# A change to a kernel

A Trainium2 kernel in Tile. Each change is traced through the code before it is run; then its result is given, and at the end why.

## The inputs

From the reference program:

~~~python
kernel_name = 'mk_decoder_postln_d4_seqx_r8_d1dc69'
~~~

The reference program's inputs, by name, type and shape:

~~~text
x: float32 [8, 128, 128]
ctx_1024: float32 [8, 128, 128]
mask_Bx1xSxS2_bk1: bool [8, 1, 128, 128]
L0_attn_Wk: float32 [128, 128]
L0_attn_Wv: float32 [128, 128]
L0_attn_Wr: float32 [128, 128]
L0_attn_time_decay: float32 [128]
L0_attn_time_first: float32 [128]
L0_xattn_gamma_media: float32 [128]
L0_xattn_beta_media: float32 [128]
L0_xattn_gamma_lat: float32 [128]
L0_xattn_beta_lat: float32 [128]
L0_xattn_Wq: float32 [128, 1024]
L0_xattn_bq: float32 [1024]
L0_xattn_Wkv: float32 [128, 2048]
L0_xattn_bkv: float32 [2048]
L0_xattn_Wo: float32 [1024, 128]
L0_xattn_bo: float32 [128]
L0_ffn_router_w: float32 [8, 128]
L0_ffn_w13: float32 [8, 128, 512]
L0_ffn_w2: float32 [8, 256, 128]
L1_attn_rot_w: float32 [3, 128]
L1_attn_scale: float32 [1]
L1_attn_bias: float32 []
L1_xattn_Wq: float32 [128, 128]
L1_xattn_bq: float32 [128]
L1_xattn_Wk: float32 [128, 128]
L1_xattn_bk: float32 [128]
L1_xattn_Wv: float32 [128, 128]
L1_xattn_bv: float32 [128]
L1_xattn_Wo: float32 [128, 128]
L1_xattn_bo: float32 [128]
L1_ffn_w_gate: float32 [384, 128]
L1_ffn_w_up: float32 [384, 128]
L1_ffn_w_down: float32 [128, 384]
L2_attn_mix_k: float32 [1, 1, 128]
L2_attn_mix_v: float32 [1, 1, 128]
L2_attn_mix_r: float32 [1, 1, 128]
L2_attn_W_key: float32 [128, 128]
L2_attn_W_value: float32 [128, 128]
L2_attn_W_receptance: float32 [128, 128]
L2_attn_W_output: float32 [128, 128]
L2_attn_time_decay: float32 [16]
L2_attn_time_first: float32 [16]
L2_xattn_wq: float32 [128, 128]
L2_xattn_bq: float32 [128]
L2_xattn_wk: float32 [128, 128]
L2_xattn_bk: float32 [128]
L2_xattn_wv: float32 [128, 128]
L2_xattn_bv: float32 [128]
L2_xattn_wo: float32 [128, 128]
L2_xattn_bo: float32 [128]
L2_ffn_ln1_w: float32 [128]
L2_ffn_ln2_w: float32 [128]
L2_ffn_wq: float32 [128, 128]
L2_ffn_wk: float32 [128, 64]
L2_ffn_wv: float32 [128, 64]
L2_ffn_wo: float32 [128, 128]
L2_ffn_router_w: float32 [128, 8]
L2_ffn_w_gate: float32 [8, 128, 448]
L2_ffn_w_up: float32 [8, 128, 448]
L2_ffn_w_down: float32 [8, 448, 128]
L3_attn_A_log: float32 [64]
L3_attn_WB: float32 [64, 128]
L3_attn_WC: float32 [128, 64]
L3_attn_D: float32 [128]
L3_attn_Wg: float32 [64, 128]
L3_attn_bg: float32 [64]
L3_attn_Wout: float32 [128, 128]
L3_attn_bout: float32 [128]
L3_attn_gamma: float32 [128]
L3_attn_beta: float32 [128]
L3_ffn_router_w: float32 [160, 128]
L3_ffn_expert_bias: float32 [160]
L3_ffn_w_gate: float32 [160, 64, 128]
L3_ffn_w_down: float32 [160, 128, 64]
L3_ffn_w_gate_shared: float32 [64, 128]
L3_ffn_w_down_shared: float32 [128, 64]
~~~

## The kernel

This version passes the check below. Parts that the changes do not touch are left out, as marked.

~~~python
from contextlib import ExitStack
import numpy as np
import concourse.bass as bass
import concourse.tile as tile
from concourse import bass_isa, mybir
from concourse._compat import with_exitstack
F32 = mybir.dt.float32
BF16 = mybir.dt.bfloat16
U8 = mybir.dt.uint8
U32 = mybir.dt.uint32
I32 = mybir.dt.int32
AF = mybir.ActivationFunctionType
ALU = mybir.AluOpType
AX = mybir.AxisListType
PSUM = bass.MemoryType.PSUM
DRAM = bass.MemoryType.DRAM
P = 128
B = 8
T = 128
D = 128
NT = B * T
NH = 16
HD = 8
FMAX = float(np.finfo(np.float32).max)
FMIN = float(np.finfo(np.float32).tiny)
ROUND = 12582912.0
MASKED = -3.0e38
SCALE0 = float(np.float32(P ** -0.5))
RSQRT8 = float(np.float32(1.0) / np.sqrt(np.float32(8.0)))
CONST = {}
_at = 0
for _name, _n in (
    ("ident", 128),
# ... lines 34 to 41 left out
    ("tidx", 128),
    ("ones", 128),
    ("below", 80),
    ("index", 1),
# ... lines 46 to 85 left out
for _name, _n in (
# ... lines 87 to 97 left out
    ("ebias", 160),
# ... lines 99 to 112 left out
for _name, _n in (
# ... lines 114 to 116 left out
    ("wb3", 64),
    ("wg3", 64),
    ("wc3", 128),
    ("rw3", 160),
    ("wgs", 64),
    ("wds", 128),
):
    MISC[_name] = (_at, _at + _n)
    _at += _n
NMISC = _at
E0, I0 = 8, 256
E2, M2 = 8, 448
CH8 = 4
LAG8 = 12
# ... lines 131 to 136 stand in the diff
def tile_decoder(
    ctx: ExitStack,
    tc: tile.TileContext,
    x_nat: bass.AP,
    x_T: bass.AP,
    ctx_nat: bass.AP,
    ctx_T: bass.AP,
    mask: bass.AP,
    consts: bass.AP,
    vecs: bass.AP,
    rows: bass.AP,
    squares: bass.AP,
    misc: bass.AP,
    w_q0: bass.AP,
    w_kv0: bass.AP,
    w_o0: bass.AP,
    w_moe0: bass.AP,
    w_quant: bass.AP,
    w_moe2: bass.AP,
    w_moe3: bass.AP,
    out: bass.AP,
):
    nc = tc.nc
    const = ctx.enter_context(tc.tile_pool(name="const", bufs=1))
    state = ctx.enter_context(tc.tile_pool(name="state", bufs=2))
    work = ctx.enter_context(tc.tile_pool(name="work", bufs=3))
# ... lines 163 to 168 stand in the diff
    def two_pools():
        nonlocal ps_mm, ps_sc
        ps_mm = banks.enter_context(tc.tile_pool(name="ps_mm", bufs=2, space=PSUM))
        ps_sc = banks.enter_context(tc.tile_pool(name="ps_sc", bufs=2, space=PSUM))
    ps_mm = ps_sc = None
    two_pools()
    dram = ctx.enter_context(tc.tile_pool(name="dram", bufs=1, space=DRAM))
    xT0 = state.tile([P, NT], F32, tag="xT", name="xT_in")
    nc.sync.dma_start(out=xT0, in_=x_T)
    sq_sb = const.tile([P, len(SQUARE), D], F32, name="sq_sb")
    nc.sync.dma_start(out=sq_sb[:, 0:3], in_=squares[:, 0:3])
    vec_sb = const.tile([P, NVEC], F32, name="vec_sb")
    nc.scalar.dma_start(out=vec_sb, in_=vecs)
    x0 = state.tile([P, B, D], F32, tag="x", name="x_in")
    nc.scalar.dma_start(out=x0, in_=x_nat)
    const_sb = const.tile([P, NCONST], F32, name="const_sb")
    nc.scalar.dma_start(out=const_sb, in_=consts)
    ctx_sb = const.tile([P, B, D], F32, name="ctx_sb")
    nc.sync.dma_start(out=ctx_sb, in_=ctx_nat)
    wq0_sb = stream.tile([P, 8, P], F32, tag="w", name="wq0_sb")
    nc.sync.dma_start(out=wq0_sb, in_=w_q0)
    wkv0_sb = stream.tile([P, 16, P], F32, tag="w", name="wkv0_sb")
    nc.sync.dma_start(out=wkv0_sb, in_=w_kv0)
    row_sb = const.tile([P, NROW], F32, name="row_sb")
    nc.scalar.dma_start(out=row_sb, in_=rows.partition_broadcast(P))
    wo0_sb = stream.tile([P, 8, D], F32, tag="w", name="wo0_sb")
    nc.sync.dma_start(out=wo0_sb, in_=w_o0)
    misc_sb = const.tile([P, NMISC], F32, name="misc_sb")
# ... lines 197 to 206 stand in the diff
        return const_sb[:, a:b]
    def vec(name, n=P, at=0, cols=1):
        a = VEC[name][0] + at
        return vec_sb[:n, a : a + cols]
    def row(name):
        a, b = ROW[name]
        return row_sb[:, a:b]
    def sq(name):
        return sq_sb[:, SQUARE.index(name), :]
    def msc(name, n=P):
# ... lines 217 to 223 stand in the diff
        return t
    eps5 = fill(1e-5, "eps5")
# ... lines 226 to 234 stand in the diff
    turn = [0]
    def copy(dst, src):
        turn[0] += 1
        if turn[0] % 2:
            nc.vector.tensor_copy(dst, src)
        else:
            nc.scalar.copy(dst, src)
    def mm(dst, lhsT, rhs, start=True, stop=True):
        nc.tensor.matmul(dst, lhsT, rhs, start=start, stop=stop)
    def half(ap, i):
        return ap[:, i * 512 : (i + 1) * 512]
    def tok(ap, b):
        return ap[:, b * T : (b + 1) * T]
    def spread(ap, n):
        return ap.unsqueeze(2).to_broadcast([ap.shape[0], ap.shape[1], n])
    def repeat(ap, n):
        return ap.unsqueeze(1).to_broadcast([ap.shape[0], n, ap.shape[1]])
    def project(lhsT, rhs, evac, m=P):
        for i in range(2):
            ps = ps_mm.tile([P, 512], F32, tag="mm", name="ps_proj")
            mm(ps[:m], lhsT, half(rhs, i))
            evac(i, ps[:m])
    def to_T(src, evac):
        ps = ps_tr.tile([P, 4, P], F32, tag="tr", name="ps_T")
        for i in range(4):
            nc.tensor.transpose(ps[:, i, :], src[:, i, :], ident)
        evac(ps)
    def root_inv(var, n, eps, tag):
# ... lines 263 to 265 left out
        nc.vector.reciprocal(r, sd)
        return r
    def normed(dst, src):
        mv = small.tile([P, 4, 2], F32, tag="ln_mv", name="ln_mv")
        for i in range(4):
            st = small.tile([P, 6], F32, tag="ln_st", name="ln_st")
            nc.vector.bn_stats(st, src[:, i, :])
            nc.vector.bn_aggr(mv[:, i, :], st)
        r = root_inv(mv[:, :, 1], 4, eps5, "ln")
        for i in range(4):
            nc.vector.tensor_scalar(
                dst[:, i, :], src[:, i, :], mv[:, i, 0:1], r[:, i : i + 1], ALU.subtract, ALU.mult
            )
    def rms_normed(dst, src):
        ms = small.tile([P, 4], F32, tag="rms_ms", name="rms_ms")
        for i in range(4):
            sqr = work.tile([P, D], F32, tag="rms_sq", name="rms_sq")
            nc.scalar.activation(sqr, src[:, i, :], AF.Square, accum_out=ms[:, i : i + 1])
# ... lines 284 to 286 left out
        for i in range(4):
            nc.vector.tensor_scalar_mul(dst[:, i, :], src[:, i, :], r[:, i : i + 1])
    def biased(x, name, biases=None):
        xb = work.tile([P, B, D], F32, tag="xb", name="xb", bufs=1)
        nc.gpsimd.tensor_tensor(xb, x, repeat(row(name) if biases is None else biases, B), ALU.add)
        return xb
    class Finish:
# ... lines 294 to 296 left out
            self.xT = None if last else state.tile([P, NT], F32, tag="xT", name="x_T")
        def norm(self, i, delta):
            part = slice(4 * i, 4 * i + 4)
            h = delta
            if self.resid is not None:
                h = work.tile([P, 4, D], F32, tag="fin_h", name="fin_h", bufs=2)
                nc.vector.tensor_tensor(h, delta, self.resid[:, part, :], ALU.add)
            normed(self.x[:, part, :], h)
            if self.last:
                nc.sync.dma_start(out=out[:, part, :], in_=self.x[:, part, :])
        def turn(self, i):
            if not self.last:
                to_T(
                    self.x[:, 4 * i : 4 * i + 4, :],
                    lambda ps: nc.scalar.copy(half(self.xT, i), ps.rearrange("p a b -> p (a b)")),
# ... lines 312 to 318 left out
    def mm_out(lhsT, rhs, i, n=P):
        ps = ps_out.tile([P, 4, D], F32, tag="out", name="ps_o")
        for j in range(4):
            mm(ps[:, j, :], tok(lhsT, 4 * i + j)[:n], rhs)
        return ps
    def softmax8(lg):
        mx = small.tile([P, B], F32, tag="g_mx", name="g_mx")
        nc.vector.tensor_reduce(mx, lg, AX.X, ALU.max)
        sh = small.tile([P, B, 8], F32, tag="g_sh", name="g_sh")
        nc.vector.tensor_tensor(sh, lg, spread(mx, 8), ALU.subtract)
# ... lines 329 to 331 left out
        nc.vector.tensor_reduce(sm, ex, AX.X, ALU.add)
        rs = small.tile([P, B], F32, tag="g_rs", name="g_rs")
        nc.vector.reciprocal(rs, sm)
        pr = small.tile([P, B, 8], F32, tag="g_pr", name="g_pr")
        nc.vector.tensor_tensor(pr, ex, spread(rs, 8), ALU.mult)
        return pr
    def top2(xt, rw, eps):
        lg = ps_out.tile([P, B, 8], F32, tag="out", name="ps_lg")
        for b in range(B):
            mm(lg[:, b, :], tok(xt, b), rw)
        pr = softmax8(lg)
        shape = [P, B, 8, 8]
        other = pr.unsqueeze(2).to_broadcast(shape)
        own = pr.unsqueeze(3).to_broadcast(shape)
        gt = work.tile(shape, F32, tag="g_gt", name="g_gt", bufs=1)
        nc.vector.tensor_tensor(gt, other, own, ALU.is_gt)
        eq = work.tile(shape, F32, tag="g_eq", name="g_eq", bufs=1)
        nc.vector.tensor_tensor(eq, other, own, ALU.is_equal)
        eqf = eq.rearrange("p b e j -> p b (e j)")
        nc.vector.tensor_tensor(eqf, eqf, repeat(cst("tri"), B), ALU.mult)
        nc.vector.tensor_tensor(gt, gt, eq, ALU.add)
        rank = small.tile([P, B, 8], F32, tag="g_rank", name="g_rank")
        nc.vector.tensor_reduce(rank, gt, AX.X, ALU.add)
        sel = small.tile([P, B, 8], F32, tag="g_sel", name="g_sel")
        nc.vector.scalar_tensor_tensor(sel, rank, 2.0, pr, ALU.is_lt, ALU.mult)
        sm = small.tile([P, B], F32, tag="g_sm", name="g_sm")
        nc.vector.tensor_reduce(sm, sel, AX.X, ALU.add)
# ... lines 359 to 361 left out
        nc.vector.reciprocal(rs, sm)
        w = small.tile([P, B, 8], F32, tag="g_w", name="g_w", bufs=1)
        nc.vector.tensor_tensor(w, sel, spread(rs, 8), ALU.mult)
        return w
    vaug = []
    def make_vaug():
        pool = before_l3.enter_context(tc.tile_pool(name="va", bufs=1))
        for j in range(4):
# ... lines 370 to 372 left out
            vaug.append(t)
    def attention16(pool, qT, kT, values, heads, hm, mask_of, done):
        oT = pool.tile([P, NT], F32, tag="at_oT", name="at_oT", bufs=1)
        banks.close()
        ps_s4 = banks.enter_context(tc.tile_pool(name="ps_s4", bufs=1, space=PSUM))
        ps, pT, avs, o, sh = {}, {}, {}, {}, {}
        def scores(b):
            kx = pool.tile([P, 4, T], F32, tag="kx", name="kx", bufs=2)
            nc.gpsimd.tensor_tensor(kx, repeat(tok(kT, b), 4), spread(cst(hm), T), ALU.mult)
            ps[b] = [ps_s4.tile([P, 2, 4, T], F32, tag=f"s4{k}", name="ps_s") for k in range(2)]
            mask = mask_of(b)
            if mask is not None:
                for g in range(4):
                    mm(ps[b][g // 2][:, g % 2], ident_bf, repeat(mask, 4), True, False)
            for g in range(4):
                rows = slice(32 * g, 32 * g + 32)
                mm(ps[b][g // 2][:, g % 2], tok(qT, b)[rows], kx[rows], mask is None, True)
        def shifted(b):
            sh[b] = [None, None]
            nmx = [None, None]
            for k in (1, 0):
# ... lines 394 to 396 left out
                nc.vector.tensor_reduce(nmx[k], flat, AX.X, ALU.max, negate=True)
# ... lines 398 to 402 left out
            nc.vector.tensor_tensor(
                sh[b][0].rearrange("p g i t -> p (g i) t"), flat, spread(nmx[0], T), ALU.add
            )
        def probs(b, g):
            p = pool.tile([P, 4, T], F32, tag="pT", name="at_pT", bufs=6)
            to_T(sh[b][g // 2][:, g % 2], lambda t: nc.scalar.activation(p, t, AF.Exp))
            pT[b, g] = p
        def outputs(b):
            av = ps_out.tile([P, 4, T], F32, tag="out", name="ps_av")
            for g in (2, 3, 0, 1):
                p = pT.pop((b, g))
# ... lines 414 to 417 left out
        def natural(b):
# ... lines 419 to 421 left out
            t = ps_out.tile([P, 4, P], F32, tag="out", name="ps_av")
            for i in range(4):
                nc.tensor.transpose(t[:, i, :], avs[b][:, i, :], ident)
            heads_of = t.rearrange("p g (i c) -> p (g i) c", c=32)
            nc.vector.reciprocal(rs, heads_of[:, :, HD])
            nc.vector.tensor_tensor(o[b // 4][:, b % 4], heads_of[:, :, 0:HD], spread(rs, HD), ALU.mult)
        def gathered(i):
            to_T(
                o[i].rearrange("p a h d -> p a (h d)"),
                lambda t: copy(half(oT, i), t.rearrange("p a b -> p (a b)")),
            )
        with tc.manual_schedule(engines={mybir.EngineType.PE}):
            scores(0)
            values(0)
            for b in range(B + 3):
# ... lines 437 to 444 left out
                if 1 < b <= B + 1:
                    natural(b - 2)
                if b < B:
                    probs(b, 2)
                    probs(b, 3)
                if b + 1 < B:
                    scores(b + 1)
                if b < B:
                    probs(b, 0)
                    probs(b, 1)
                if b in (5, 9):
                    gathered(b // 4 - 1)
                if b == 7:
                    done(0, oT, 1)
# ... lines 459 to 465 stand in the diff
        nc.vector.tensor_reduce(am, blocks, AX.X, ALU.max, apply_absolute_value=True)
        s = pool.tile([P, 36], F32, name="wq_s")
        nc.vector.tensor_scalar(s, am, 1.0 / 7.0, 1e-12, ALU.mult, ALU.max)
        r = pool.tile([P, 36], F32, name="wq_r")
        nc.vector.reciprocal(r, s)
        q = pool.tile([P, 36, 32], F32, name="wq_q")
        nc.vector.tensor_tensor(q, blocks, spread(r, 32), ALU.mult)
        nc.vector.tensor_scalar(q, q, ROUND, -ROUND, ALU.add, ALU.add)
        nc.vector.tensor_scalar(q, q, -8.0, 7.0, ALU.max, ALU.min)
        nc.vector.tensor_tensor(q, q, spread(s, 32), ALU.mult)
        qw = q.rearrange("p (a c) k -> p a (c k)", c=4)
        for g in range(3):
            ps = ps_tr.tile([P, 4, P], F32, tag="tr", name="ps_T")
            for i in range(3):
                nc.tensor.transpose(ps[:, i, :], qw[:, 3 * g + i, :], ident)
            copy(quantT[:, 3 * g : 3 * g + 3, :], ps[:, 0:3, :])
    def l0_attn(x, xT):
        with tc.tile_pool(name="l0a", bufs=1) as pool:
# ... lines 484 to 489 left out
            project(sq("L0r"), xT, lambda i, ps: nc.scalar.activation(half(r, i), ps, AF.Sigmoid))
            def scan(i, ps):
                for j in range(4):
                    nc.vector.tensor_tensor_scan(
                        tok(s, 4 * i + j),
                        nw.to_broadcast([P, T]),
                        tok(ps, j),
# ... lines 497 to 505 left out
    keep0 = early.enter_context(tc.tile_pool(name="l0k", bufs=1))
# ... lines 507 to 511 left out
    def fold_weights():
        with tc.tile_pool(name="l0p", bufs=1) as fold:
            for dst, lhs, rhs in ((qk0, wq0_sb, wkv0_sb), (vo0, wkv0_sb[:, 8:16], wo0_sb)):
                for g in range(2):
                    ps = ps_mm.tile([P, 4, P], F32, tag="mm", name="ps_w")
                    for j in range(4):
                        mm(ps[:, j, :], lhs[:, 4 * g + j, :], rhs[:, 4 * g + j, :])
                    if dst is qk0:
                        nc.scalar.activation(dst[:, 4 * g : 4 * g + 4, :], ps, AF.Copy, scale=SCALE0)
                    else:
                        nc.vector.tensor_copy(dst[:, 4 * g : 4 * g + 4, :], ps)
            both = tile_of(fold, "x0_bb", [P, 8])
            nc.vector.tensor_tensor(both, vec("bq0", cols=8), vec("bk0", cols=8), ALU.mult)
            ones = tile_of(fold, "x0_one", [P, P])
            nc.gpsimd.memset(ones, 1.0)
            ps = ps_sc.tile([P, 3, 8], F32, tag="sc", name="ps_b")
            for h in range(8):
                mm(ps[:, 0, h : h + 1], wkv0_sb[:, h, :], vec("bq0", at=h))
                mm(ps[:, 1, h : h + 1], wq0_sb[:, h, :], vec("bk0", at=h))
            mm(ps[:, 2, :], ones, both)
            nc.vector.tensor_scalar_mul(bias0, ps, SCALE0)
            ps = ps_out.tile([P, D], F32, tag="out", name="ps_r")
            for h in range(8):
                mm(ps, vec("bv0", at=h).to_broadcast([P, P]), wo0_sb[:, h, :], h == 0, h == 7)
            nc.vector.tensor_tensor(row0, ps, row("bo0"), ALU.add)
    def normed_side(side, src, names):
        for i in range(2):
            part = slice(4 * i, 4 * i + 4)
            n = work.tile([P, 4, D], F32, tag="x0_n", name="x0_n", bufs=2)
            normed(n, src[:, part, :])
            to_T(
                n,
                lambda ps: nc.vector.tensor_scalar(
                    kvT[:, part, side, :], ps, vec(names[0]), vec(names[1]), ALU.mult, ALU.add
                ),
            )
            nat = kv_nat[side][:, part, :]
            nc.gpsimd.tensor_tensor(nat, n, repeat(row(names[0]), 4), ALU.mult)
            nc.gpsimd.tensor_tensor(nat, nat, repeat(row(names[1]), 4), ALU.add)
    def l0_xattn(x, xT):
        normed_side(0, ctx_sb, ("g_media", "b_media"))
        fold_weights()
        xb = biased(x, None, row0)
        with tc.tile_pool(name="l0x", bufs=2) as pool:
            normed_side(1, x, ("g_lat", "b_lat"))
            cps = ps_out.tile([P, B, 8], F32, tag="out", name="ps_c")
# ... lines 558 to 560 left out
            nc.vector.tensor_tensor(cq, cps, repeat(bias0[:, 2, :], B), ALU.add)
            qs, pTs, oTs, sc, outs = {}, {}, {}, {}, {}
            f = Finish(xb)
            def queries(b):
                q = tile_of(pool, "x0_q", [P, 8, T], bufs=3)
                for g in range(2):
                    ps = ps_mm.tile([P, 4, T], F32, tag="mm", name="ps_q")
                    for j in range(4):
                        mm(ps[:, j, :], qk0[:, 4 * g + j, :], kvT[:, b, 1, :])
                    four = slice(4 * g, 4 * g + 4)
                    nc.vector.tensor_tensor(q[:, four, :], ps, spread(bias0[:, 0, four], T), ALU.add)
# ... lines 572 to 574 left out
                ps = ps_sc.tile([P, 2, 256], F32, tag="sc", name="ps_s")
# ... lines 576 to 578 left out
            def probs(u):
# ... lines 580 to 587 left out
                pr = tile_of(pool, "x0_p", [P, 2, 256], bufs=3)
# ... lines 589 to 597 left out
            def turned(u, pr):
                b, hp = divmod(u, 4)
                if hp == 0:
                    pTs[b] = tile_of(pool, "x0_pT", [P, 2, 8, T])
                to_T(
                    pr.rearrange("p j (s t) -> p (j s) t", s=2),
                    lambda t: copy(
                        pTs[b][:, :, 2 * hp : 2 * hp + 2, :].rearrange("p s j t -> p j s t"),
                        t.rearrange("p (j s) t -> p j s t", s=2),
                    ),
                )
            def gathered(b, g):
                if g == 0:
                    oTs[b] = tile_of(pool, "x0_oT", [P, 8, T])
                po = ps_mm.tile([P, 4, T], F32, tag="mm", name="ps_oT")
# ... lines 613 to 646 left out
    def experts8(pool, xt, acc, w, load, nk, ck):
        for e in range(8):
            gate, up, down = load(e)
            for i in range(2):
                hT = tile_of(pool, "e_h", [P, nk, 512])
                for c in range(nk):
                    pg = ps_mm.tile([P, 512], F32, tag="mm", name="ps_g")
                    mm(pg[:ck], gate[:, c * ck : (c + 1) * ck], half(xt, i))
                    pu = ps_sc.tile([P, 512], F32, tag="sc", name="ps_u")
# ... lines 656 to 659 left out
                po = ps_out.tile([P, 4, D], F32, tag="out", name="ps_o")
# ... lines 661 to 668 left out
    def packed8(pool, xt, rw, eps, weights, inter, name):
# ... lines 670 to 672 left out
        loaded, spans, hs, accs = {}, {}, {}, []
# ... lines 674 to 676 left out
                ps = ps_tr.tile([P, 4, P], F32, tag="tr", name="ps_T")
# ... lines 678 to 697 left out
        def up(k):
            c, i = divmod(k, 2)
            gate, up_, _ = chunk(c)
            pg = ps_mm.tile([P, 512], F32, tag="mm", name="ps_g")
            mm(pg, gate, half(xt, i))
            pu = ps_sc.tile([P, 512], F32, tag="sc", name="ps_u")
            mm(pu, up_, half(xt, i))
            g = tile_of(pool, "e_g", [P, 512], bufs=3)
            nc.scalar.activation(g, pg, AF.Silu)
            h = tile_of(pool, "e_h", [P, 512], bufs=LAG8 + 1)
            nc.vector.tensor_tensor(h, g, pu, ALU.mult)
            hs[k] = h
# ... lines 710 to 712 left out
        def down(k):
            c, i = divmod(k, 2)
            mm(acc[i], chunk(c)[2], hs.pop(k), c == 0, c == n - 1)
        with tc.manual_schedule(engines={mybir.EngineType.PE}):
            for k in range(2 * n + LAG8):
                if k == LAG8 - 3:
                    weights_out()
                if k == LAG8:
                    acc = [ps_out.tile([P, 512], F32, tag="out", name="ps_acc") for _ in range(2)]
# ... lines 722 to 731 left out
            ps = ps_tr.tile([P, 4, P], F32, tag="tr", name="ps_T")
# ... lines 733 to 736 left out
    def l0_ffn(x, xT):
        with tc.tile_pool(name="l0f", bufs=2) as pool:
            w = top2(xT, msc("rw0"), 1e-6)
            acc = tile_of(pool, "e_acc", [P, B, D], bufs=1)
# ... lines 741 to 751 left out
    def l1_attn(x, xT):
        with tc.tile_pool(name="l1a", bufs=2) as pool:
            def few(tag, n=3):
                return tile_of(pool, tag, [P, n], bufs=1)
            c_, s_ = vec("rot_c", cols=3), vec("rot_s", cols=3)
# ... lines 757 to 782 left out
            def delta(i):
                ps = ps_sc.tile([P, 4, T], F32, tag="sc", name="ps_s")
# ... lines 785 to 790 left out
                pr = tile_of(pool, "l1_p", [P, 4, T])
# ... lines 792 to 798 left out
                po = ps_out.tile([P, 4, D], F32, tag="out", name="ps_o")
# ... lines 800 to 814 left out
    def xattn16(x, xT, pre, bq, bk, bv, bo, mask_of):
        xb = biased(x, bo)
        with tc.tile_pool(name="xa" + pre, bufs=2) as pool:
# ... lines 818 to 847 left out
    def l1_ffn(x, xT):
        qmax = 32767.0
        with tc.tile_pool(name="l1f", bufs=1) as pool:
# ... lines 851 to 869 left out
            up, gate, sig = wide("q_up"), wide("q_gate"), wide("q_sig")
# ... lines 871 to 884 left out
            def delta(i):
                ps = ps_out.tile([P, 4, D], F32, tag="out", name="ps_o")
                for j in range(4):
                    for c in range(3):
                        at = c * NT + (4 * i + j) * T
# ... lines 890 to 892 left out
    def l2_attn(x, xT):
        with tc.tile_pool(name="l2a", bufs=1) as pool:
# ... lines 895 to 961 left out
    def l2_ffn(x, xT):
        with tc.tile_pool(name="l2x", bufs=1) as keep:
            x2 = tile_of(keep, "l2_x2", [P, B, D])
            def rms_T(pool, src, w, tag):
                dst = tile_of(pool, tag)
                for i in range(2):
                    n = tile_of(pool, "rms_n", [P, 4, D], bufs=2)
                    rms_normed(n, src[:, 4 * i : 4 * i + 4, :])
                    to_T(
                        n,
                        lambda ps: nc.scalar.activation(
                            half(dst, i), ps.rearrange("p a b -> p (a b)"), AF.Copy, scale=vec(w)
                        ),
                    )
                return dst
            with tc.tile_pool(name="l2at", bufs=1) as pool:
                hT = rms_T(pool, x, "ln1", "l2_hT")
                def turned(a, b, tag):
                    dst, sw = tile_of(pool, tag), tile_of(pool, "l2_sw")
                    def view(ap):
                        return ap.rearrange("p (b t) -> p b t", t=T)
                    project(
                        sq(b),
                        hT,
                        lambda i, ps: nc.vector.tensor_tensor(
                            view(half(sw, i)), view(ps), repeat(cst("sin"), 4), ALU.mult
                        ),
                    )
                    def rest(i, ps):
                        nc.vector.tensor_tensor(view(half(dst, i)), view(ps), repeat(cst("cos"), 4), ALU.mult)
                        nc.gpsimd.tensor_tensor(half(dst, i), half(dst, i), half(sw, i), ALU.add)
                    project(sq(a), hT, rest)
                    return dst
                qT, kT = turned("f2q", "f2qs", "l2_q"), turned("f2k", "f2ks", "l2_k")
                def values(i):
                    pv = ps_out.tile([P, 4, 64], F32, tag="out", name="ps_v")
                    for j in range(4):
                        mm(pv[:, j, :], tok(hT, 4 * i + j), msc("wv2"))
                    for j in range(4):
                        copy(vaug[j][:, 0:8, 0:HD], pv[:, j, :].rearrange("p (h d) -> p h d", d=HD))
                def done(i, oT, step):
                    if step == 0:
                        part = slice(4 * i, 4 * i + 4)
                        nc.vector.tensor_tensor(x2[:, part, :], mm_out(oT, sq("f2o"), i), x[:, part, :], ALU.add)
                attention16(pool, qT, kT, values, lambda h: h // 2, "hm4s", lambda b: causal_bf, done)
            with tc.tile_pool(name="l2m", bufs=2) as pool:
# ... lines 1008 to 1010 left out
                return finish(xx, packed8(pool, hT, msc("rw2"), 0.0, w_moe2, M2, "w2_d"))
    def l3_attn(x, xT):
        S = 64
        xb = biased(x, "bout")
        with tc.tile_pool(name="l3a", bufs=1) as pool:
            a = tile_of(pool, "l3_A", [S, 1])
            nc.scalar.activation(a, vec("a_log", S), AF.Exp)
            g, u, st = (tile_of(pool, t, [S, NT]) for t in ("l3_g", "l3_u", "l3_st"))
            project(
                msc("wg3"),
                xT,
                lambda i, ps: nc.scalar.activation(half(g, i), ps, AF.Sigmoid, bias=vec("bg", S)),
                S,
            )
            project(
                msc("wb3"),
# ... lines 1027 to 1030 left out
            for b in range(B):
                nc.vector.tensor_tensor_scan(
                    tok(st, b), a.to_broadcast([S, T]), tok(u, b), 0.0, ALU.mult, ALU.add
                )
            dx = tile_of(pool, "l3_dx", [P, B, D])
            nc.gpsimd.tensor_tensor(dx, x, repeat(row("d3"), B), ALU.mult)
            nc.gpsimd.tensor_tensor(dx, dx, x, ALU.add)
            hT = tile_of(pool, "l3_hT")
            for i in range(2):
                h = tile_of(pool, "l3_h", [P, 4, D], bufs=2)
                nc.vector.tensor_tensor(h, mm_out(st, msc("wc3", S), i, S), dx[:, 4 * i : 4 * i + 4, :], ALU.add)
                n = tile_of(pool, "l3_n", [P, 4, D], bufs=2)
                normed(n, h)
                to_T(
# ... lines 1045 to 1052 left out
                    ),
                )
            return finish(xb, lambda i: mm_out(hT, sq("a3o"), i))
    def l3_xattn(x, xT):
        with tc.tile_pool(name="l3x", bufs=2) as pool:
            def delta(i):
                ps = ps_mm.tile([P, 4, T], F32, tag="mm", name="ps_h")
                for j in range(4):
                    mm(ps[:, j, :], tok(ctxT_sb, 4 * i + j), tok(xT, 4 * i + j))
                aT = tile_of(pool, "l3_a", [P, 4, T])
                nc.scalar.activation(aT, ps, AF.Gelu_apprx_tanh)
                po = ps_out.tile([P, 4, D], F32, tag="out", name="ps_o")
                for j in range(4):
                    mm(po[:, j, :], aT[:, j, :], ctx_sb[:, 4 * i + j, :])
# ... lines 1067 to 1221 stand in the diff
            return f.x, f.xT
    def load_w3():
        pool = ctx.enter_context(tc.tile_pool(name="l3w", bufs=1))
        w = pool.tile([P, H3, 2, P], F32, name="w3")
        for c in range(0, H3, CH3):
            nc.sync.dma_start(out=w[:, c : c + CH3], in_=w_moe3[:, c : c + CH3])
        return w
    w3 = None
    layers = [
        l0_attn, l0_xattn, l0_ffn,
        l1_attn, l1_xattn, l1_ffn,
        l2_attn, l2_xattn, l2_ffn,
        l3_attn, l3_xattn, l3_ffn,
    ]
    x, xT = x0, xT0
    for layer in layers:
        if layer is l1_attn:
            make_vaug()
        x, xT = layer(x, xT)
        if layer is l0_xattn:
            early.close()
        if layer is l2_ffn:
            before_l3.close()
            w3 = load_w3()
def _constants():
    c = np.zeros((P, NCONST), np.float32)
    def put(name, a):
        lo, hi = CONST[name]
        c[:, lo:hi] = a
    i = np.arange(P)
    put("ident", np.eye(P))
    put("bones", i[:, None] // HD == i[None, :] // HD)
    j = np.zeros((P, P))
    j[i, i ^ 1] = np.where(i % 2 == 0, 1.0, -1.0)
    put("jsign", j)
    own = i[:, None] % 32 // HD == np.arange(4)[None, :]
    put("hm4", own)
    put("hm4s", own * RSQRT8)
    put("causal", np.where(i[None, :] <= i[:, None], 0.0, MASKED))
    inv = np.float32(1.0) / np.float32(10000.0) ** (np.arange(0, HD, 2, dtype=np.float32) / np.float32(HD))
    ang = (np.arange(T, dtype=np.float32)[:, None] * inv[None, :]).astype(np.float32)
    own = ang.T[i % 4]
    put("cos", np.cos(own))
    put("sin", np.where((i % HD < 4)[:, None], -np.sin(own), np.sin(own)))
    e = np.arange(8)
    put("tri", (e[None, :] < e[:, None]).reshape(1, 64))
    put("tidx", np.arange(T)[None, :])
    put("ones", 1.0)
    put("below", i[:, None] < np.arange(H3)[None, :])
    put("index", i[:, None])
    return c
def _packed(z):
# ... lines 1274 to 1282 left out
    def put(name, a):
        a = np.asarray(a)
        lo, hi = VEC[name]
        v[: a.shape[0], lo:hi] = a.reshape(a.shape[0], -1)
    rot = z["L1_attn_rot_w"].reshape(3, 64, 2)
    put("decay0", z["L0_attn_time_decay"])
# ... lines 1289 to 1294 left out
    ):
        put(n, z[k])
    put("bq0", z["L0_xattn_bq"].reshape(8, P).T)
    put("bk0", z["L0_xattn_bkv"][:1024].reshape(8, P).T)
    put("bv0", z["L0_xattn_bkv"][1024:].reshape(8, P).T)
    put("rot_c", np.repeat(rot[:, :, 0], 2, axis=1).T)
    put("rot_s", np.repeat(rot[:, :, 1], 2, axis=1).T)
    put("scale1", np.broadcast_to(z["L1_attn_scale"].reshape(1), (P,)))
    put("bias1", np.broadcast_to(z["L1_attn_bias"].reshape(1), (P,)))
    for n in ("mix_k", "mix_v", "mix_r"):
        put(n, z["L2_attn_" + n].reshape(P))
    put("decay2", np.repeat(z["L2_attn_time_decay"], HD))
    put("first2", np.repeat(z["L2_attn_time_first"], HD))
# ... lines 1308 to 1370 left out
    wg = z["L3_ffn_w_gate"].reshape(E3 * I3, D).T.reshape(D, H3, P)
    wd = z["L3_ffn_w_down"].transpose(0, 2, 1).reshape(H3, P, D).transpose(1, 0, 2)
    f["w_moe3"] = np.ascontiguousarray(np.stack([wg, wd], axis=2))
    return f
def kernel(**inputs):
# ... lines 1376 to 1380 left out
    for name, a in packed.items():
        a = np.ascontiguousarray(a)
        arrays[f"in_{name}_dram"] = a
        args.append(nc.dram_tensor(f"in_{name}_dram", a.shape, mybir.dt.from_np(a.dtype), kind="ExternalInput").ap())
    args.append(nc.dram_tensor("out_0_dram", (T, B, D), F32, kind="ExternalOutput").ap())
# ... lines 1386 to 1389 left out
~~~

## The check

Each version is built for the chip and then run in the instruction-level simulator with its race detector on. The run must end, and the outputs must be finite and agree with the reference within bounds. A version can fail by a data race, a semaphore race, a deadlock, NaN or inf, wrong values, a read of memory that it has not written, or a refusal by the build. The simulator fills memory that was never written with NaN and refuses most reads of bytes that still belong to an earlier tile. Tile gives a tile its slot at its first write; tiles of one tag take their slots in the order in which the code first writes them, while other ready work may be reordered; a deadlock over slots is found when the kernel is built.

## Change 1, to the kernel above

~~~diff
--- before.py
+++ after.py
@@ -131,6 +131,8 @@
 E3, I3 = 160, 64
 H3 = E3 // 2
 N3 = 32
+UP_BY = ((mybir.EngineType.Pool, 0, 6), (mybir.EngineType.DVE, 6, 8))
+DOWN_BY = ((mybir.EngineType.SP, 0, 5), (mybir.EngineType.Activation, 5, 8))
 CH3 = 8
 W0COLS = 2 * I0 + 2 * D
 @with_exitstack
@@ -163,6 +165,7 @@
     small = ctx.enter_context(tc.tile_pool(name="small", bufs=6))
     before_l3 = ctx.enter_context(ExitStack())
     stream = before_l3.enter_context(tc.tile_pool(name="stream", bufs=5))
+    mid = before_l3.enter_context(tc.tile_pool(name="mid", bufs=1))
     ps_tr = ctx.enter_context(tc.tile_pool(name="ps_tr", bufs=2, space=PSUM))
     ps_out = ctx.enter_context(tc.tile_pool(name="ps_out", bufs=2, space=PSUM))
     banks = ctx.enter_context(ExitStack())
@@ -197,10 +200,10 @@
     nc.sync.dma_start(out=misc_sb, in_=misc)
     ctxT_sb = const.tile([P, NT], F32, name="ctxT_sb")
     nc.sync.dma_start(out=ctxT_sb, in_=ctx_T)
-    quant_sb = const.tile([P, 9, P], F32, name="quant_sb")
+    quant_sb = mid.tile([P, 9, P], F32, name="quant_sb")
     nc.sync.dma_start(out=quant_sb, in_=w_quant)
     nc.sync.dma_start(out=sq_sb[:, 3:], in_=squares[:, 3:])
-    mask_sb = const.tile([P, B, T], U8, name="mask_sb")
+    mask_sb = mid.tile([P, B, T], U8, name="mask_sb")
     nc.sync.dma_start(out=mask_sb, in_=mask)
     def cst(name):
         a, b = CONST[name]
@@ -217,7 +220,9 @@
         a, b = MISC[name]
         return misc_sb[:n, a:b]
     ident = cst("ident")
-    ones3, below3, index3 = cst("ones"), cst("below")[:H3], cst("index")[:H3]
+    ones3, below3 = cst("ones"), cst("below")[:H3]
+    index16 = const.tile([H3, 1], BF16, name="index16")
+    nc.vector.tensor_copy(index16, cst("index")[:H3])
     def fill(value, name):
         t = const.tile([P, 1], F32, name=name)
         nc.vector.memset(t, value)
@@ -226,9 +231,9 @@
     eps6 = fill(1e-6, "eps6")
     ident_bf = const.tile([P, P], BF16, name="ident_bf")
     nc.vector.tensor_copy(ident_bf, ident)
-    causal_bf = const.tile([P, T], BF16, name="causal_bf")
+    causal_bf = mid.tile([P, T], BF16, name="causal_bf")
     nc.vector.tensor_copy(causal_bf, cst("causal"))
-    mask_bf = const.tile([P, B, T], BF16, name="mask_bf")
+    mask_bf = mid.tile([P, B, T], BF16, name="mask_bf")
     nc.gpsimd.tensor_scalar(mask_bf, mask_sb, -1e15, None, ALU.mult)
     def tile_of(pool, tag, shape=None, bufs=None):
         return pool.tile(shape or [P, NT], F32, tag=tag, name=tag, bufs=bufs)
@@ -459,7 +464,7 @@
             done(1, oT, 1)
         banks.close()
         two_pools()
-    quantT = const.tile([P, 9, P], F32, name="quantT")
+    quantT = mid.tile([P, 9, P], F32, name="quantT")
     with tc.tile_pool(name="wq", bufs=1) as pool:
         blocks = quant_sb.rearrange("p a (c k) -> p (a c) k", k=32)
         am = pool.tile([P, 36], F32, name="wq_am")
@@ -1067,155 +1072,204 @@
                 return po
             return finish(x, delta)
     def l3_ffn(x, xT):
+        pe, pool_, dve = mybir.EngineType.PE, mybir.EngineType.Pool, mybir.EngineType.DVE
+        act, sp = mybir.EngineType.Activation, mybir.EngineType.SP
         with tc.tile_pool(name="l3f", bufs=2) as pool:
-            cbT = tile_of(pool, "l3_cbT", [H3, 2, B, T], bufs=1)
-            m8 = tile_of(pool, "l3_m8", [P, B, 8], bufs=1)
-            sums, scales = (tile_of(pool, t, [P, B], bufs=1) for t in ("l3_sm", "l3_sc"))
+            def few(tag, shape, dtype=F32):
+                return pool.tile(shape, dtype, tag=tag, name=tag, bufs=1)
+            cbT = few("l3_cbT", [H3, 2, B, T])
+            lg, cb = few("l3_lg", [P, B, E3]), few("l3_cb", [P, B, 2, H3])
+            m8 = few("l3_m8", [P, B, 8])
+            sums = few("l3_sm", [P, B])
+            flag = few("l3_flag", [H3, 2, B])
+            acc = work.tile([P, B, D], F32, tag="xb", name="l3_acc", bufs=1)
             used = ps_mm.tile([H3, 2, B], F32, tag="mm", name="ps_used")
-            probs, cbs = [], []
+            hs = []
+            def logits(bs):
+                ps = ps_sc.tile([P, len(bs), E3], F32, tag="sc", name="ps_lg")
+                for k, b in enumerate(bs):
+                    mm(ps[:, k, :], tok(xT, b), msc("rw3"))
+                part = lg[:, bs[0] : bs[-1] + 1, :]
+                nc.vector.tensor_tensor(part, ps, repeat(row("ebias"), len(bs)), ALU.add)
+                nc.scalar.activation(part, part, AF.Sigmoid)
             def chosen(b):
-                ps = ps_out.tile([P, E3], F32, tag="out", name="ps_lg")
-                mm(ps, tok(xT, b), msc("rw3"), True, False)
-                mm(ps, ones3[0:1, :], row("ebias")[0:1, :], False, True)
-                pr = tile_of(pool, "l3_pr", [P, E3])
-                nc.scalar.activation(pr, ps, AF.Sigmoid)
-                nc.vector.max(m8[:, b, :], pr)
+                nc.vector.max(m8[:, b, :], lg[:, b, :])
                 rest = tile_of(pool, "l3_rest", [P, E3])
-                nc.vector.match_replace(rest, m8[:, b, :], pr, -1.0)
-                nc.vector.tensor_reduce(sums[:, b : b + 1], m8[:, b, :], AX.X, ALU.add)
-                nc.vector.tensor_scalar(sums[:, b : b + 1], sums[:, b : b + 1], 1e-9, 0.4, ALU.add, ALU.mult)
-                nc.vector.reciprocal(scales[:, b : b + 1], sums[:, b : b + 1])
-                cb = tile_of(pool, "l3_cb", [P, 2, H3], bufs=2)
+                nc.vector.match_replace(rest, m8[:, b, :], lg[:, b, :], -1.0)
                 nc.vector.scalar_tensor_tensor(
-                    cb, rest.rearrange("p (e j) -> p j e", j=2), 0.0, pr.rearrange("p (e j) -> p j e", j=2),
-                    ALU.is_lt, ALU.mult,
+                    cb[:, b], rest.rearrange("p (e j) -> p j e", j=2), 0.0,
+                    lg[:, b, :].rearrange("p (e j) -> p j e", j=2), ALU.is_lt, ALU.mult,
                 )
-                nc.scalar.activation(cb, cb, AF.Copy, scale=scales[:, b : b + 1])
-                pt = ps_tr.tile([H3, 2, T], F32, tag="tr", name="ps_T")
                 for j in range(2):
-                    mm(used[:, j, b : b + 1], cb[:, j, :], ones3[:, 0:1])
-                    nc.tensor.transpose(pt[:, j, :], cb[:, j, :], ident)
-                copy(cbT[:, :, b, :], pt)
-            for b in range(B):
-                chosen(b)
-            def few(tag, shape):
-                return tile_of(pool, tag, shape, bufs=1)
-            flag = few("l3_flag", [H3, 2, B])
-            nc.vector.tensor_single_scalar(flag, used, 0.0, ALU.is_gt)
-            ranks = ps_sc.tile([P, 2, 2, B], F32, tag="sc", name="ps_rank")
-            mm(ranks[:H3, 0], below3, flag)
-            mm(ranks[:, 1], ones3[:H3, :], flag)
-            items = few("l3_items", [P, 4, B])
-            number, ends, starts = items[:, 0], items[:, 1], items[:, 2]
-            nc.vector.tensor_copy(items[:, 3], ranks[:, 1, 0])
-            nc.vector.tensor_tensor(number, items[:, 3], ranks[:, 1, 1], ALU.max)
-            nc.vector.tensor_scalar(number, number, 0.25, 0.375, ALU.mult, ALU.add)
-            nc.vector.tensor_scalar(number, number, ROUND, -ROUND, ALU.add, ALU.add)
-            nc.vector.tensor_tensor_scan(ends, ones3[:, 0:B], number, 0.0, ALU.mult, ALU.add)
-            nc.vector.tensor_tensor(starts, ends, number, ALU.subtract)
-            place = few("l3_place", [H3, 2, B])
-            nc.vector.scalar_tensor_tensor(
-                place, repeat(starts[:H3], 2), 4.0, ranks[:H3, 0], ALU.mult, ALU.add
-            )
-            nc.vector.scalar_tensor_tensor(place, place, 1.0, flag, ALU.add, ALU.mult)
-            total_i = pool.tile([1, 1], I32, tag="l3_total", name="l3_total", bufs=1)
-            nc.vector.tensor_copy(total_i, ends[0:1, B - 1 : B])
-            acc = work.tile([P, B, D], F32, tag="xb", name="l3_acc", bufs=1)
-            for i in range(2):
+                    mm(used[:, j, b : b + 1], cb[:, b, j, :], ones3[:, 0:1])
+            def scaled(i):
+                part = slice(4 * i, 4 * i + 4)
+                nc.vector.tensor_reduce(sums[:, part], m8[:, part, :], AX.X, ALU.add)
+                nc.vector.tensor_scalar(sums[:, part], sums[:, part], 1e-9, 0.4, ALU.add, ALU.mult)
+                nc.vector.reciprocal(sums[:, part], sums[:, part])
+                for b in range(4 * i, 4 * i + 4):
+                    nc.scalar.activation(cb[:, b], cb[:, b], AF.Copy, scale=sums[:, b : b + 1])
+            def by_expert(i):
+                for h in range(2):
+                    pt = ps_tr.tile([H3, 2, 2, T], F32, tag="tr", name="ps_T")
+                    for k in range(2):
+                        for j in range(2):
+                            nc.tensor.transpose(pt[:, j, k, :], cb[:, 4 * i + 2 * h + k, j, :], ident)
+                    nc.scalar.copy(cbT[:, :, 4 * i + 2 * h : 4 * i + 2 * h + 2, :], pt)
+            def shared_up(i):
                 ps = ps_mm.tile([P, 512], F32, tag="mm", name="ps_proj")
                 mm(ps[:64], msc("wgs"), half(xT, i))
-                hs = tile_of(pool, "l3_hs", [64, 512])
-                nc.scalar.activation(hs, ps[:64], AF.Silu)
+                hs.append(work.tile([64, 512], F32, tag=("g_gt", "g_eq")[i], name="l3_hs", bufs=1))
+                nc.scalar.activation(hs[i], ps[:64], AF.Silu)
+            def shared_down(i):
                 po = ps_out.tile([P, 4, D], F32, tag="out", name="ps_o")
                 for j in range(4):
-                    mm(po[:, j, :], tok(hs, j), msc("wds", 64))
+                    mm(po[:, j, :], tok(hs[i], j), msc("wds", 64))
                 part = slice(4 * i, 4 * i + 4)
                 nc.vector.tensor_tensor(acc[:, part, :], po, x[:, part, :], ALU.add)
-            halves = [
-                [work.tile([P, 4, T], F32, tag=t, name="l3_h", bufs=n) for t, n in tags]
-                for tags in ((("x0_n", 2), ("x0_n", 2)), (("g_gt", 1), ("g_eq", 1)))
-            ]
-            for i in range(2):
-                for j in range(2):
-                    nc.gpsimd.memset(halves[i][j], 0.0)
-            def round_of_items(k):
-                pairs = 4 * N3
-                hot = tile_of(pool, "l3_hot", [H3, 2, B, pairs], bufs=1)
+            def places():
+                nc.vector.tensor_single_scalar(flag, used, 0.0, ALU.is_gt)
+                ranks = ps_sc.tile([P, 2, 2, B], F32, tag="sc", name="ps_rank")
+                mm(ranks[:, 1], ones3[:H3, :], flag)
+                mm(ranks[:H3, 0], below3, flag)
+                number, ends, starts = (few("l3_" + t, [P, B]) for t in ("number", "ends", "starts"))
+                nc.vector.tensor_copy(starts, ranks[:, 1, 0])
+                nc.vector.tensor_tensor(number, starts, ranks[:, 1, 1], ALU.max)
+                nc.vector.tensor_scalar(number, number, 0.25, 0.375, ALU.mult, ALU.add)
+                nc.vector.tensor_scalar(number, number, ROUND, -ROUND, ALU.add, ALU.add)
+                nc.vector.tensor_tensor_scan(ends, ones3[:, 0:B], number, 0.0, ALU.mult, ALU.add)
+                nc.vector.tensor_tensor(starts, ends, number, ALU.subtract)
+                place = few("l3_place", [H3, 2, B])
+                nc.vector.scalar_tensor_tensor(
+                    place, repeat(starts[:H3], 2), 4.0, ranks[:H3, 0], ALU.mult, ALU.add
+                )
+                nc.vector.scalar_tensor_tensor(place, place, 1.0, flag, ALU.add, ALU.mult)
+                return ends, place
+            with tc.manual_schedule(engines={pe}):
+                logits((0, 1, 2))
+                logits((3, 4, 5))
+                logits((6, 7))
+                for b in range(B):
+                    chosen(b)
+                    if b == 3:
+                        scaled(0)
+                    if b == 4:
+                        by_expert(0)
+                ends, place = places()
+                scaled(1)
+                shared_up(0)
+                by_expert(1)
+            total_i = few("l3_total", [1, 1], I32)
+            nc.vector.tensor_copy(total_i, ends[0:1, B - 1 : B])
+            pairs = 4 * N3
+            def one_hot(dst, k):
                 for j in range(2):
                     nc.vector.scalar_tensor_tensor(
-                        hot[:, j], spread(place[:, j], pairs), float(-pairs * k - 1), repeat(cst("tidx")[:H3, 0:pairs], B),
-                        ALU.add, ALU.is_equal,
+                        dst[:, j], spread(place[:, j], pairs), float(-pairs * k - 1),
+                        repeat(cst("tidx")[:H3, 0:pairs], B), ALU.add, ALU.is_equal,
                     )
+            def round_of_items(k, shared):
+                hot16 = few("l3_hot16", [H3, 2, B, pairs], BF16)
+                one_hot(hot16, k)
                 lists = ps_sc.tile([1, pairs, 2], F32, tag="sc", name="ps_list")
                 for j in range(2):
                     for b in range(B):
-                        mm(lists[:, :, j], index3, hot[:, j, b, :], b == 0, b == B - 1)
-                experts = pool.tile([1, 2 * pairs], I32, tag="l3_exp", name="l3_exp", bufs=1)
+                        mm(lists[:, :, j], index16, hot16[:, j, b, :], b == 0, b == B - 1)
+                experts = few("l3_exp", [1, 2 * pairs], I32)
                 nc.vector.tensor_copy(experts, lists.rearrange("p a j -> p (a j)"))
-                later = tile_of(pool, "l3_later", [1, N3, B], bufs=1)
+                later = few("l3_later", [1, N3, B])
                 nc.vector.scalar_tensor_tensor(
                     later, spread(cst("tidx")[0:1, 0:N3], B), float(N3 * k), repeat(ends[0:1], N3), ALU.add, ALU.is_ge
                 )
-                seqs = tile_of(pool, "l3_seqf", [1, N3], bufs=1)
+                seqs = few("l3_seqf", [1, N3])
                 nc.vector.tensor_reduce(seqs, later, AX.X, ALU.add)
-                seq = pool.tile([1, N3], I32, tag="l3_seq", name="l3_seq", bufs=1)
+                seq = few("l3_seq", [1, N3], I32)
                 nc.vector.tensor_scalar_min(seq, seqs, float(B - 1))
+                hot = few("l3_hot", [H3, 2, B, pairs])
+                one_hot(hot, k)
+                if shared:
+                    shared_up(1)
+                    shared_down(0)
+                    shared_down(1)
                 ps = ps_mm.tile([P, pairs, 2], F32, tag="mm", name="ps_comb")
                 for j in range(2):
                     for b in range(B):
                         mm(ps[:, :, j], cbT[:, j, b, :], hot[:, j, b, :], b == 0, b == B - 1)
-                comb = tile_of(pool, "l3_comb", [P, 2 * pairs], bufs=1)
+                comb = few("l3_comb", [P, 2 * pairs])
                 nc.scalar.copy(comb, ps.rearrange("p a j -> p (a j)"))
-                def loaded(t, at, n, engines, top):
+                def loaded(t, at, n, engine, top):
                     return nc.values_load_multi_w_load_instructions(
-                        t[:, at : at + n], engines=engines, min_val=0, max_val=top,
+                        t[:, at : at + n], engines=[engine], min_val=0, max_val=top,
                         skip_runtime_bounds_check_because="sums of one-hot rows times indices in range",
                     )[1]
-                pe, pool_, dve = mybir.EngineType.PE, mybir.EngineType.Pool, mybir.EngineType.DVE
-                group, regs, gs = {}, {}, {}
-                def gate(o):
+                group, xis, wgs, wds, gs, hTs = {}, {}, {}, {}, {}, {}
+                def fetched(o):
                     if o % 8 == 0:
-                        group[o // 8] = loaded(seq, o, 8, [pool_, dve], B - 1)
+                        group[o // 8] = loaded(seq, o, 8, dve, B - 1)
                     b = group[o // 8][o % 8]
                     xi = tile_of(pool, "l3_xi", [P, T], bufs=3)
-                    nc.gpsimd.tensor_copy(xi, xT.rearrange("p (b t) -> p b t", t=T)[:, bass.ds(b, 1), :])
-                    regs[o] = loaded(experts, 8 * o, 8, [pe], H3 - 1)
+                    nc.vector.tensor_copy(xi, xT.rearrange("p (b t) -> p b t", t=T)[:, bass.ds(b, 1), :])
+                    wg = tile_of(pool, "l3_wg", [P, 8, I3], bufs=3)
+                    wd = tile_of(pool, "l3_wd", [P, 4, D], bufs=3)
+                    up_by, down_by = [], []
+                    for ways, by in ((UP_BY, up_by), (DOWN_BY, down_by)):
+                        for e, a, c in ways:
+                            vs = loaded(experts, 8 * o + a, c - a, e, H3 - 1)
+                            by.extend((e, c_, v) for c_, v in zip(range(a, c), vs))
+                    def put(e, dst, src):
+                        if e is sp:
+                            nc.sync.dma_start(out=dst, in_=src)
+                        elif e is act:
+                            nc.scalar.copy(dst, src)
+                        elif e is dve:
+                            nc.vector.tensor_copy(dst, src)
+                        else:
+                            nc.gpsimd.tensor_copy(dst, src)
+                    for e, c, v in up_by:
+                        put(e, wg[:, c : c + 1, :], w3[:, bass.ds(v, 1), 0, I3 * (c % 2) : I3 * (c % 2 + 1)])
+                    for e, c, v in down_by:
+                        rows_ = slice(I3 * (c % 2), I3 * (c % 2 + 1))
+                        put(e, wd[rows_, c // 2 : c // 2 + 1, :], w3[rows_, bass.ds(v, 1), 1, :])
+                    xis[o], wgs[o], wds[o] = xi, wg, wd
+                def up(o):
                     ps = ps_mm.tile([P, 8, I3], F32, tag="mm", name="ps_g")
-                    for c in range(8):
-                        mm(ps[:, c, :], xi, w3[:, bass.ds(regs[o][c], 1), 0, I3 * (c % 2) : I3 * (c % 2 + 1)])
-                    g = tile_of(pool, "l3_g", [P, 8, I3], bufs=3)
+                    mm(ps, xis.pop(o), wgs.pop(o))
+                    g = work.tile([P, 8, I3], F32, tag="fin_h", name="l3_g", bufs=2)
                     nc.scalar.activation(g, ps, AF.Silu)
                     nc.vector.tensor_tensor(g, g, spread(comb[:, 8 * o : 8 * o + 8], I3), ALU.mult)
                     gs[o] = g
                 def turned(o):
-                    h = halves[o % 2]
-                    def evac(t):
-                        nc.scalar.copy(h[0][0:I3], t[0:I3])
-                        nc.vector.tensor_copy(h[1][I3:P], t[I3:P])
-                    to_T(gs.pop(o).rearrange("p (a j) i -> p a (j i)", j=2), evac)
+                    h = work.tile([P, 4, T], F32, tag="x0_n", name="l3_h", bufs=2)
+                    to_T(gs.pop(o).rearrange("p (a j) i -> p a (j i)", j=2), lambda t: nc.scalar.copy(h, t))
+                    hTs[o] = h
                 def down(o):
                     po = ps_out.tile([P, D], F32, tag="out", name="ps_acc")
-                    for c in range(8):
-                        w = w3[:, bass.ds(regs[o][c], 1), 1, :]
-                        mm(po, halves[o % 2][c % 2][:, c // 2, :], w, c == 0, c == 7)
+                    h, wd = hTs.pop(o), wds.pop(o)
+                    for c in range(4):
+                        mm(po, h[:, c, :], wd[:, c, :], c == 0, c == 3)
                     a = acc[:, bass.ds(group[o // 8][o % 8], 1), :].rearrange("p b d -> p (b d)")
                     nc.vector.tensor_tensor(a, a, po, ALU.add)
-                with tc.manual_schedule(engines={pe, pool_, dve}):
-                    for o in range(N3 + 2):
-                        if o < N3:
-                            gate(o)
-                        if o > 1:
-                            down(o - 2)
-                        if 0 < o <= N3:
-                            turned(o - 1)
-            round_of_items(0)
+                fetched(0)
+                fetched(1)
+                for o in range(N3 + 2):
+                    if o < N3:
+                        up(o)
+                    if o + 2 < N3:
+                        fetched(o + 2)
+                    if o > 1:
+                        down(o - 2)
+                    if 0 < o <= N3:
+                        turned(o - 1)
+            with tc.manual_schedule(engines={pe, pool_, dve, act, sp}):
+                round_of_items(0, True)
             total = nc.values_load(
                 total_i, min_val=0, max_val=B * H3 // 4,
                 skip_runtime_bounds_check_because="a count of flags",
             )
             with tc.If(total > N3):
-                for k in range(1, -(-B * (H3 // 4) // N3)):
-                    round_of_items(k)
+                with tc.manual_schedule(engines={pe, pool_, dve, act, sp}):
+                    for k in range(1, -(-B * (H3 // 4) // N3)):
+                        round_of_items(k, False)
             f = Finish(None, last=True)
             for i in range(2):
                 f.norm(i, acc[:, 4 * i : 4 * i + 4, :])
~~~

### Trace

1. Hunks in order.
- `UP_BY`, `DOWN_BY`: gate slices c=0..5 on Pool, 6..7 on DVE; down slices c=0..4 on SP, 5..7 on ACT.
- New pool `mid`, entered into `before_l3` after `stream`.
- `quant_sb`, `mask_sb`, `causal_bf`, `mask_bf`, `quantT` move from `const` to `mid`.
- `index16` [80,1] BF16 replaces `index3`.
- `l3_ffn` routing: `logits` into tag "sc", `chosen`, `scaled`, `by_expert` into "tr", `places`; `hs` takes tags "g_gt"/"g_eq".
- `round_of_items`: `hot16` BF16, `fetched` copies weights at register offsets into `wg`, `wd`; `up` is one matmul; `g` on "fin_h", `h` on "x0_n"; `halves` and their memsets go; manual order over five engines.

2. Pool `mid`. It opens after `stream` and before the PSUM pools and `early`, and closes with `before_l3.close()` after `l2_ffn`, order va, mid, stream. Are its tiles read later? `causal_bf` is read in `l2_ffn`, before the close. `quant_sb` is read in the `wq` block. The printed lines of `l3_attn` and `l3_xattn` use `ctxT_sb`, `ctx_sb`, `misc`, all still in `const`. The readers of `mask_bf` and `quantT` are left out; no printed layer-3 line names them.

3. SBUF in layer 3, per partition. Freed from `const`: 4608+1024+256+2048+4608 = 12544 B. Added in "l3f": `lg` 5120, `cb` 5120 (was 1280), `hot16` 4096, `wg` 3×2048, `wd` 3×2048 = 26624. Removed: old cb 1280, `l3_pr` 1280, `l3_hs` 4096, `l3_g` 6144 = 12800. Net 26624−12800−12544 = +1280 B. `w3` is 80×2×128×4 = 81920 as before. The total cannot be formed from the printed lines; growth is small.

4. PSUM sizes. `logits` tile 3×160×4 = 1920 B, one bank; each `mm` is its own start/stop group on disjoint columns, nothing accumulates. `pt` [80,2,2,128] is 2048 B. `up` writes 8×64 = 512 fp32 columns, exactly one bank. `lists` and the comb `ps` are 128×2×4 = 1024 B. There j=0 finishes b=0..7 before j=1 starts; the Trainium skill, "PSUM — Partial Sum Buffer", states a first matmul clears bits and not data, so the j=0 columns survive.

5. PSUM slots under PE order. "sc" (2 slots): logits 1, 2, then 3 waits for the DVE add of 1, which needs only PE work already done. `ranks` waits on logits 2, `lists` on logits 3. "mm" (2 slots): `used` lives until `flag`; `shared_up(0)` takes the other; `shared_up(1)` needs `used` released, which `places` did; comb needs the Silu of `shared_up(0)`. No cycle forms.

6. Routing values. `match_replace` marks the top 8 with −1; `rest < 0` times `lg` gives `cb`, as before. `used` now reads `cb[:, b]` before scaling; the scale is positive, so `is_gt 0` gives the same flag. `scaled(0)` at b=3 follows `chosen(0..3)`, so `m8[:,0:4]` is written; the in-place ACT scale follows the PE reads as write-after-read. `by_expert(i)`: `pt[:, j, k]` holds sequence 4i+2h+k, copied to `cbT[:, :, 4i+2h : 4i+2h+2]`; i=0,1 and h=0,1 cover b=0..7. `by_expert(1)` follows `scaled(1)`. `starts` first holds `ranks[:,1,0]`, is read by the max, then overwritten: one PSUM input per instruction. `ranks[:H3,0]` is read only on 80 rows.

7. BF16 lists. Indices 0..79 and 0/1 are exact in bf16; the compare in `one_hot` runs on fp32 inputs; accumulation is fp32 in PSUM. Both matmul operands are BF16. Each column has at most one hit, so the value lies in 0..79, 0 for an empty place, where `comb` is 0.

8. `acc` is first written in `shared_down(0)`, `(1)` of round 0, covering b=0..7, before any `down`. `hs[0]`, `hs[1]` sit on different one-slot tags, [64,512] = 2048 B, equal to the "g_gt" size 8×8×8×4.

9. Layout of `wd`. c=0 writes rows 0:64 of column 0, c=1 rows 64:128 of column 0, up to c=6,7 for column 3: all of [128,4,128] is written. `h[:, a, :]` holds (j i) on partitions, expert 2a on 0:64 and 2a+1 on 64:128; `w3[rows_, v, 1, :]` matches from `_packed`. Four matmuls of K=128 equal the earlier eight with zeroed halves, so the memsets have no remaining reader. `wg` c=0..7 is fully written, parity `c % 2` picks the columns.

10. Loop order: fetched(0), fetched(1); o=0: up(0), fetched(2); o=1: up(1), fetched(3), turned(0); o=2: up(2), fetched(4), down(0), turned(1). All five engines keep this order.
- `xi`, `wg` (3 slots): fetched(3) needs tile 0, released by up(0) on PE. Earlier in order, closed.
- `g` (2 slots): g(2) needs g(0), released by turned(0) at o=1. Closed.
- `h` (2 slots): h(2) at o=3 follows down(1) and down(0). Closed.
- `wd` (3 slots): `wd(o)` is read only in down(o), at trip o+2. fetched(3) at o=1 needs the slot of wd(0), freed by down(0) at o=2. Live tiles then: wd 0,1,2,3, four against three.

11. Does that stall or lock? The first write of wd(3) is the SP DMA, c=0, which waits for down(0) on PE. ACT writes c=5..7 of wd(3) with `nc.scalar.copy`, and these need the same slot, so they too wait for down(0). ACT order at o=1: Silu of up(1), the loads and copies of fetched(3), then `nc.scalar.copy(h, t)` of turned(0). The same page states that ScalarE's queue is strict FIFO, and `act` is in the `manual_schedule` set. down(0) reads `h(0)`, whose only writer stands behind the blocked wd(3) copies. Cycle: wd(3) copy on ACT → release of wd(0) → down(0) matmuls → h(0) copy on ACT → behind the wd(3) copy. A second loop exists through PE order: up(2) precedes down(0), its reads are met, so PE is not the blocker; the ACT loop alone is enough. The earlier version left ACT out of the manual set and had no `wd`. The lock arises in round 0, on any input.

12. Remaining places. The new operands at register offsets are sources in SBUF for Pool, DVE, ACT and an SP DMA, each with registers loaded on its own engine; at most 8+2 on DVE per item, 6 on Pool, 5 on SP, 3 on ACT. The Trainium skill does not say whether the builder accepts an SBUF-to-SBUF DMA at a register offset; a refusal there is possible, not shown. `group` is loaded on DVE only, and both users (`xi` copy, `acc` add) are DVE. At o=31 the last trips run down(30), turned(31), down(31) with the dictionaries matched.

13. Weighing. Values, coverage and PSUM use close in steps 4 to 9. Space and the register-offset DMA are open but unsupported by any printed line. The `wd` slot cycle of step 11 is certain on every schedule that keeps the written order on ACT, and a deadlock over slots is found at build. The forecast is a deadlock at fetched(3) of round 0.

Verdict before the run: it deadlocks (chance of passing: 10 in 100).

### Result

The version deadlocked.

~~~text
DeadlockException: Deadlock detected!
Tile l3_wd_6451 (needed by I-6501, InstTensorCopy from kernel.py::1223) is waiting for a slot of tag 'l3_wd' (without tag= or offset=, a tile's tag is its name) of pool 'l3f' (bufs=3); all of that tag's slots are held by l3_wd_6273, l3_wd_6329, l3_wd_6390.
Tile l3_wg_6666 (needed by I-6704, InstTensorCopy from kernel.py::1227) is waiting for a slot of tag 'l3_wg' (without tag= or offset=, a tile's tag is its name) of pool 'l3f' (bufs=3); all of that tag's slots are held by l3_wg_6450, l3_wg_6518, l3_wg_6592.
If the tiles on a line above must be live at the same time, raise bufs= for their tag or give some of them another tag.
  line 1440, in kernel: with tile.TileContext(nc) as tc:
~~~

## Trying a fix

Step 11 found this fault. I-6501 is its wd(3) ACT copy: l3_wd_6451 waits on l3_wd_6273, _6329, _6390, items 0 to 2. The l3_wg_6666 line is Pool's wg(6), stuck behind it. Fetching wd one trip later closes the cycle within three slots.

~~~diff
--- before.py
+++ after.py
@@ -1204,4 +1204,19 @@
                     )[1]
                 group, xis, wgs, wds, gs, hTs = {}, {}, {}, {}, {}, {}
+                def put(e, dst, src):
+                    if e is sp:
+                        nc.sync.dma_start(out=dst, in_=src)
+                    elif e is act:
+                        nc.scalar.copy(dst, src)
+                    elif e is dve:
+                        nc.vector.tensor_copy(dst, src)
+                    else:
+                        nc.gpsimd.tensor_copy(dst, src)
+                def shares(o, ways):
+                    by = []
+                    for e, a, c in ways:
+                        vs = loaded(experts, 8 * o + a, c - a, e, H3 - 1)
+                        by.extend((e, c_, v) for c_, v in zip(range(a, c), vs))
+                    return by
                 def fetched(o):
                     if o % 8 == 0:
@@ -1211,25 +1226,13 @@
                     nc.vector.tensor_copy(xi, xT.rearrange("p (b t) -> p b t", t=T)[:, bass.ds(b, 1), :])
                     wg = tile_of(pool, "l3_wg", [P, 8, I3], bufs=3)
+                    for e, c, v in shares(o, UP_BY):
+                        put(e, wg[:, c : c + 1, :], w3[:, bass.ds(v, 1), 0, I3 * (c % 2) : I3 * (c % 2 + 1)])
+                    xis[o], wgs[o] = xi, wg
+                def fetched_down(o):
                     wd = tile_of(pool, "l3_wd", [P, 4, D], bufs=3)
-                    up_by, down_by = [], []
-                    for ways, by in ((UP_BY, up_by), (DOWN_BY, down_by)):
-                        for e, a, c in ways:
-                            vs = loaded(experts, 8 * o + a, c - a, e, H3 - 1)
-                            by.extend((e, c_, v) for c_, v in zip(range(a, c), vs))
-                    def put(e, dst, src):
-                        if e is sp:
-                            nc.sync.dma_start(out=dst, in_=src)
-                        elif e is act:
-                            nc.scalar.copy(dst, src)
-                        elif e is dve:
-                            nc.vector.tensor_copy(dst, src)
-                        else:
-                            nc.gpsimd.tensor_copy(dst, src)
-                    for e, c, v in up_by:
-                        put(e, wg[:, c : c + 1, :], w3[:, bass.ds(v, 1), 0, I3 * (c % 2) : I3 * (c % 2 + 1)])
-                    for e, c, v in down_by:
+                    for e, c, v in shares(o, DOWN_BY):
                         rows_ = slice(I3 * (c % 2), I3 * (c % 2 + 1))
                         put(e, wd[rows_, c // 2 : c // 2 + 1, :], w3[rows_, bass.ds(v, 1), 1, :])
-                    xis[o], wgs[o], wds[o] = xi, wg, wd
+                    wds[o] = wd
                 def up(o):
                     ps = ps_mm.tile([P, 8, I3], F32, tag="mm", name="ps_g")
@@ -1252,4 +1255,5 @@
                 fetched(0)
                 fetched(1)
+                fetched_down(0)
                 for o in range(N3 + 2):
                     if o < N3:
@@ -1257,4 +1261,6 @@
                     if o + 2 < N3:
                         fetched(o + 2)
+                    if o + 1 < N3:
+                        fetched_down(o + 1)
                     if o > 1:
                         down(o - 2)
~~~

At trip o, wd(o+1) waits for down(o-2) on PE. Its h(o-2) was copied by ACT at trip o-1, ahead of the waiting copies, so no cycle remains. The gate fetch keeps its distance, every wd is still written before its matmul, and no SBUF is added. A second fault, such as the space total, register pressure or the SP DMA at a register offset, may have been hidden; these weigh less than the closed cycle. Chance of passing: 80 in 100.

The patched version passed the check.

The run confirms that fetching `wd` a trip later, at three slots, removes the deadlock, and that no second fault shows in the check; the patched version was not run on a chip. The patch cures the fault and adds no order beyond the written one. The try's words "closes the cycle" are to be read as "breaks the cycle". It gives up one trip of read-ahead: `wd(o)` is now requested three trips before `down(o)`, not four. The gate fetch keeps its distance and its three slots.

## Why change 1 failed

A tile gets its slot at its first write, and `manual_schedule` holds ScalarE to the written order. A request may therefore wait for a release later in the code only if nothing that the release needs stands behind the request on such an engine. The rule comes from Tile's slot allocation. Before the change there was no `wd`: `down` read `w3` directly, and ScalarE was outside the manual set.

On a chip. The build stops while the instructions are being ordered, so no program exists and nothing reaches a chip.

The trace in hindsight. Steps 10 and 11 decided it.

Step 11: "The first write of wd(3) is the SP DMA" holds in code order; the message names an InstTensorCopy in `put`, the ScalarE copy, as the instruction that needs the slot. "A second loop exists through PE order" is false: as the rest of that sentence finds, up(2) is not blocked, and PE order adds no loop of its own.

Step 12: "At o=31 the last trips run down(30), turned(31), down(31)" has the wrong trip: `down(30)` and `turned(31)` run at o=32, `down(31)` at o=33.

Steps 2, 3 and 12 left open the readers in left-out lines, the space total and the DMA at a register offset. The patched version keeps `mid`, the tile sizes and slot counts, and the `nc.sync.dma_start` from `w3` at a register offset, so its pass shows that the build accepts them and that the space fits.

To carry over. When a software-pipelined loop under `manual_schedule` prefetches into a tagged tile, count the tiles live from first write to last read against `bufs`, trip by trip. If one is over, check whether a waiting write sits, on a manually ordered engine, ahead of an instruction that the slot's release depends on.
